# A change to a kernel

A Trainium2 kernel in raw Bass. Each change is traced through the code before it is run; then its result is given, and at the end why.

## The inputs

From the reference program:

~~~python
kernel_name = 'mk_decoder_postln_d2_seqx_r8_d598a5'
~~~

The reference program's inputs, by name, type and shape:

~~~text
x: float32 [32, 128, 128]
ctx_1024: float32 [32, 128, 128]
L0_attn_Wq: float32 [128, 128]
L0_attn_bq: float32 [128]
L0_attn_Wk: float32 [128, 128]
L0_attn_bk: float32 [128]
L0_attn_Wv: float32 [128, 128]
L0_attn_bv: float32 [128]
L0_attn_Wo: float32 [128, 128]
L0_attn_bo: float32 [128]
L0_attn_dist_scale: float32 []
L0_attn_W1: float32 [128, 512]
L0_attn_b1: float32 [512]
L0_attn_W2: float32 [512, 128]
L0_attn_b2: float32 [128]
L0_attn_ln1_g: float32 [128]
L0_attn_ln1_b: float32 [128]
L0_attn_ln2_g: float32 [128]
L0_attn_ln2_b: float32 [128]
L0_xattn_Wq: float32 [128, 128]
L0_xattn_bq: float32 [128]
L0_xattn_Wk: float32 [128, 128]
L0_xattn_bk: float32 [128]
L0_xattn_Wv: float32 [128, 128]
L0_xattn_bv: float32 [128]
L0_xattn_Wo: float32 [128, 128]
L0_xattn_bo: float32 [128]
L0_ffn_Wg: float32 [8, 128]
L0_ffn_W1: float32 [8, 256, 128]
L0_ffn_b1: float32 [8, 256]
L0_ffn_W2: float32 [8, 256, 128]
L0_ffn_b2: float32 [8, 256]
L0_ffn_W3: float32 [8, 128, 256]
L0_ffn_b3: float32 [8, 128]
L1_attn_w_qkv: float32 [128, 384]
L1_attn_w_proj: float32 [128, 128]
L1_attn_b_proj: float32 [128]
L1_xattn_Wi: float32 [128, 128]
L1_xattn_bi: float32 [128]
L1_xattn_Wg: float32 [128, 128]
L1_xattn_bg: float32 [128]
L1_xattn_A: float32 [128, 128]
L1_xattn_Bm: float32 [128, 128]
L1_xattn_Wo: float32 [128, 128]
L1_xattn_bo: float32 [128]
L1_xattn_decay: float32 [1, 16, 1]
L1_ffn_switch_w: float32 [128, 8]
L1_ffn_switch_b: float32 [8]
L1_ffn_w1: float32 [8, 128, 512]
L1_ffn_b1: float32 [8, 512]
L1_ffn_w2: float32 [8, 512, 128]
L1_ffn_b2: float32 [8, 128]
~~~

## The kernel

This version passes the check below. Parts that the changes do not touch are left out, as marked.

~~~python
from contextlib import ExitStack
import numpy as np
import concourse.bass as bass
from concourse import mybir
F32 = mybir.dt.float32
BF16 = mybir.dt.bfloat16
I32 = mybir.dt.int32
U32 = mybir.dt.uint32
ACT = mybir.ActivationFunctionType
ALU = mybir.AluOpType
AX = mybir.AxisListType
P = 128
BATCH = 32
SLOTS = 4
TURNS = BATCH // SLOTS
HEADS = 16
DH = P // HEADS
G = 4
VC = 32
SCALE = float(np.float32(1.0) / np.sqrt(np.float32(DH)))
EPS = 1e-5
MASKED = -1e30
WINDOW = 64
EXPERTS = 8
# ... lines 25 to 30 left out
class Chain:
    def __init__(self, eng, sem, turn, per_turn):
        self.eng, self.sem, self.turn, self.per_turn, self.count = eng, sem, turn, per_turn, 0
    def mark(self, ins):
        ins.then_inc(self.sem, 1)
        self.count += 1
        return self.sem, self.turn * self.per_turn + self.count
    def wait(self, step):
        self.eng.wait_ge(*step)
    def close(self):
        assert self.count == self.per_turn, f"per_turn should be {self.count}"
LEAD = 8
def give_leads(eng, ctx):
    for sem in ctx.led:
        eng.sem_inc(sem, LEAD)
class Phase(ExitStack):
# ... lines 47 to 50 left out
    def sem(self, name, lead=0):
        self.sems.append(self.nc.alloc_semaphore(name))
        if lead:
            self.led.append(self.sems[-1])
        return self.sems[-1]
# ... lines 56 to 58 left out
def stand_alone(eng, c):
    eng.sem_inc(c["stood"], 1)
def bcast(ap, n):
    return ap.unsqueeze(2).to_broadcast([ap.shape[0], ap.shape[1], n])
def repeat(ap, n):
    return ap.unsqueeze(1).to_broadcast([ap.shape[0], n, ap.shape[1]])
def tile_of(big, n):
    return big[:, bass.ds(n, 1), :].rearrange("p o a -> p (o a)")
def dram_tile(d, n):
    return d[bass.ds(n, 1)].rearrange("o p a -> (o p) a")
# ... lines 69 to 73 left out
ROWS = tuple((n, P) for n in ("a_bv", "a_bo", "a_b2", "ln1_g", "ln1_b", "ln2_g", "ln2_b", "x_bv", "x_bo", "l_bo")) + (
    ("iota8", EXPERTS), ("row_base", EXPERTS), ("gate1_b", EXPERTS), ("iota_tiles", TILES0), ("ds_col", 1))
PARTS = 4
def load_constants(nc, ctx, d):
    c = dict()
    loads = []
    def sb(name, shape, dt=F32):
        return ctx.enter_context(nc.sbuf_tensor("c_" + name, shape, dt))
# ... lines 82 to 88 left out
    for k in range(PARTS):
        part = slice(k * n // PARTS, (k + 1) * n // PARTS)
        loads.append((matrices[:, part], d["matrices"][:, part]))
    rows, n = packed("rows", ROWS)
    loads.append((rows[:], d["rows"].partition_broadcast(P)))
    c["a_w2"] = c["a_w2"].rearrange("p (k n) -> p k n", n=P)
    c["bias0"] = sb("bias0", [P, HEADS, P])
    loads.append((c["bias0"][:], d["head_mask"].partition_broadcast(P)))
    c["nds"] = sb("nds", [P, 1])
    c["zeros"] = sb("zeros", [P, P])
# ... lines 99 to 104 stand in the diff
    with Phase(nc) as inner:
        loaded = inner.sem("constants_loaded")
        nds_ready = inner.sem("nds_ready")
        made = inner.sem("constants_made")
        block = inner.enter_context(nc.Block())
        @block.sync
        def _(sp):
            for tile, src in loads[0::2]:
                sp.dma_start(tile, src).then_inc(loaded, 16)
        @block.scalar
        def _(act):
            for tile, src in loads[1::2]:
                act.dma_start(tile, src).then_inc(loaded, 16)
        @block.vector
        def _(dve):
            nc.vector.memset(c["zeros"][:], 0.0)
            nc.vector.memset(c["one_row"][:], 1.0)
            nc.vector.memset(c["ones"][:], 1.0)
# ... lines 123 to 128 stand in the diff
            dve.wait_ge(nds_ready, 1)
            nc.vector.scalar_tensor_tensor(out=c["bias0"][:], in0=repeat(c["dist"][:], HEADS), scalar=c["nds"][:],
                                           in1=c["bias0"][:], op0=ALU.mult, op1=ALU.add).then_inc(made, 1)
            dve.wait_ge(made, 1)
    return c
def attention_buffers(nc, ctx, tag, ps, rope=False):
    def sb(name, shape):
        return [ctx.enter_context(nc.sbuf_tensor(f"{tag}_{name}{s}", shape, F32)) for s in range(SLOTS)]
    def sem(name, lead=0):
        return ctx.sem(f"{tag}_{name}", lead)
    b = dict(ps=ps, **{name: sem(name) for name in (
        "k_done", "k_rotated", "qv_done", "k_ready", "v_ready", "scores_done", "scores_biased", "max_ready", "probs_ready",
        "probs_transposed", "probs_t_ready", "mixed", "mix_back", "rsum_ready",
        "mix_scaled", "mix_transposed", "mixT_ready", "attn_done")})
    b["mix_copied"] = [sem("mix_copied_even"), sem("mix_copied_odd")]
    b["qm"] = sb("q_by_place", [P, G, P])
    b["kg"] = sb("k_by_group", [P, G, P])
    b["va"] = sb("values", [P, HEADS, VC])
    if rope:
        b["turned"] = sb("q_k_turned", [P, 2, P])
    b["sc"] = sb("scores", [P, G, P])
    b["nmax"] = sb("neg_max", [P, G])
    b["pr"] = sb("probs", [P, G, P])
    b["pt"] = sb("probs_t", [P, G * P])
    b["ot"] = sb("mix_t", [P, G * P])
    b["rs"] = sb("rsum", [P, HEADS])
    b["mix"] = sb("mix", [P, P])
    b["mixT"] = sb("mixT", [P, P])
# ... lines 157 to 161 left out
        nc.tensor.matmul(b["ps"]["x"][s][:, 0:P], lhsT=w["wk"][:], rhs=src[s], start=True, stop=True)\
            .then_inc(b["k_done"], 1)
def pe_queries(nc, pe, b, w, q_src, kv_src, ready):
    for s in range(SLOTS):
# ... lines 166 to 172 left out
            nc.tensor.matmul(bank_y[:, 0:P], lhsT=w["wq"][:], rhs=q_src[s], start=True, stop=True)
            v = bank_y[:, P:2 * P]
        nc.tensor.matmul(v, lhsT=kv_src[s], rhs=w["wv"][:], start=True, stop=True).then_inc(b["qv_done"], 1)
def act_keys(nc, act, b, w, m):
    for s in range(SLOTS):
        act.wait_ge(b["k_rotated" if w["rope"] else "k_done"], m * SLOTS + (s + 1))
        src = b["turned"][s][:, 1, :] if w["rope"] else b["ps"]["x"][s][:, 0:P]
        for g in range(G):
            last = nc.scalar.activation(b["kg"][s][:, g, :], src, ACT.Identity, bias=w["bk_by_group"][:, g:g + 1],
                                        scale=w["mask_k"][:, g:g + 1])
        last.then_inc(b["k_ready"], 1)
def dve_queries(nc, dve, b, w, m, chain, slots=range(SLOTS)):
    for s in slots:
        dve.wait_ge(b["qv_done"], m * SLOTS + (s + 1))
        bank_x, bank_y = b["ps"]["x"][s], b["ps"]["y"][s]
        if w["rope"]:
            both = bank_y[:].rearrange("p (a u) -> p a u", u=P)
            nc.vector.tensor_tensor(b["pr"][s][:, 0:2, :], both[:, 0:2, :], repeat(w["cos"][:], 2), ALU.mult)
            step = chain.mark(nc.vector.tensor_tensor(b["pr"][s][:, 2:4, :], both[:, 2:4, :], repeat(w["sin"][:], 2), ALU.mult))
            chain.wait(step)
            nc.vector.tensor_tensor(b["turned"][s][:], b["pr"][s][:, 0:2, :], b["pr"][s][:, 2:4, :], ALU.add)\
                .then_inc(b["k_rotated"], 1)
            nc.vector.tensor_copy(b["va"][s][:, :, 0:DH], bank_x[:, 0:P].rearrange("p (h d) -> p h d", d=DH))
# ... lines 196 to 201 left out
            nc.vector.tensor_tensor(b["va"][s][:, :, 0:DH], bank_y[:, P:2 * P].rearrange("p (h d) -> p h d", d=DH),
                                    w["bv"][:].rearrange("p (h d) -> p h d", d=DH), ALU.add).then_inc(b["v_ready"], 1)
def pe_attention(nc, pe, b, w, m, first=None, first_mix=None, beside=None):
    bank_x, bank_y = b["ps"]["x"], b["ps"]["y"]
    def mix(j, s):
# ... lines 207 to 214 left out
    def scores(j, s):
# ... lines 216 to 222 left out
    def turn(j, s):
        pe.wait_ge(b["probs_ready"], m * UNITS + (SLOTS * j + s + 1))
        for g in range(G):
            last = nc.tensor.transpose(bank_x[s][:, g * P:(g + 1) * P], b["pr"][s][:, g, :], w["ident"][:])
        last.then_inc(b["probs_transposed"], 1)
# ... lines 228 to 241 left out
            last = nc.tensor.transpose(bank_x[s][:, j * P:(j + 1) * P], b["ot"][s][:, j * P:(j + 1) * P], w["ident"][:])
# ... lines 243 to 245 left out
        nc.tensor.transpose(bank_y[s][:, 0:P], b["mix"][s][:], w["ident"][:]).then_inc(b["mix_transposed"], 1)
    for s in range(SLOTS):
        pe.wait_ge(b["mixT_ready"], m * SLOTS + (s + 1))
        nc.tensor.matmul(bank_y[s][:, P:2 * P], lhsT=b["mixT"][s][:], rhs=w["wo"][:],
                         start=True, stop=True).then_inc(b["attn_done"], 1)
def act_attention(nc, act, b, m, beside=None):
    for k in range(UNITS + 1):
        if k < UNITS:
            s = k % SLOTS
            act.wait_ge(b["max_ready"], m * UNITS + (k + 1))
            for g in range(G):
                last = nc.scalar.activation(b["pr"][s][:, g, :], b["sc"][s][:, g, :], ACT.Exp,
                                            bias=b["nmax"][s][:, g:g + 1], scale=1.0)
# ... lines 259 to 273 left out
def dve_attention(nc, dve, b, w, m, chain, beside=None):
    for k in range(UNITS):
        j, s = k // SLOTS, k % SLOTS
        dve.wait_ge(b["scores_done"], m * UNITS + (k + 1))
        bias = w["bias"][:, G * j:G * j + G, :] if w["bias_by_head"] else repeat(w["bias"][:], G)
        nc.vector.tensor_tensor(b["sc"][s][:], b["ps"]["x"][s][:].rearrange("p (g u) -> p g u", g=G), bias,
                                ALU.add).then_inc(b["scores_biased"], 1)
        dve.wait_ge(b["scores_biased"], m * UNITS + (k + 1))
        nc.vector.tensor_reduce(b["nmax"][s][:], b["sc"][s][:], AX.X, ALU.max, negate=True)\
# ... lines 283 to 287 left out
        nc.vector.tensor_copy(b["ot"][s][:], b["ps"]["y"][s][:]).then_inc(b["mix_copied"][1], 1)
    for s in range(SLOTS):
        dve.wait_ge(b["mix_back"], m * SLOTS + (s + 1))
        mixed = b["ps"]["x"][s][:].rearrange("p (h c) -> p h c", c=VC)
        nc.vector.reciprocal(b["rs"][s][:], mixed[:, :, DH]).then_inc(b["rsum_ready"], 1)
        mixed = b["ps"]["x"][s][:].rearrange("p (j g c) -> p j g c", c=VC, j=G)
        dve.wait_ge(b["rsum_ready"], m * SLOTS + (s + 1))
        nc.vector.tensor_tensor(b["mix"][s][:].rearrange("p (g j d) -> p j g d", g=G, j=G), mixed[:, :, :, 0:DH],
                                b["rs"][s][:].rearrange("p (j g) -> p j g", g=G).unsqueeze(3).to_broadcast([P, G, G, DH]),
                                ALU.mult).then_inc(b["mix_scaled"], 1)
def norm_buffers(nc, ctx, tag, c):
    def sb(name, shape):
        return ctx.enter_context(nc.sbuf_tensor(f"{tag}_{name}", shape, F32))
    return dict(c=c, stats=[sb(f"stats{s}", [P, 6]) for s in range(SLOTS)], mv=sb("mean_var", [P, SLOTS, 2]),
                ve=sb("var_eps", [P, SLOTS]), rstd=sb("rstd", [P, SLOTS]),
                var_ready=ctx.sem(f"{tag}_var_ready"), rstd_ready=ctx.sem(f"{tag}_rstd_ready"))
def dve_norm_begin(nc, dve, n, chain, src, src_step, gain=None):
    steps = list(src_step)
    for s in range(SLOTS):
        chain.wait(steps[s])
        steps[s] = chain.mark(nc.vector.bn_stats(n["stats"][s][:], src[s]))
# ... lines 309 to 311 left out
        steps[s] = chain.mark(nc.vector.bn_aggr(n["mv"][:, s, :], n["stats"][s][:]))
    chain.wait(steps[-1])
    nc.vector.tensor_scalar_add(n["ve"][:], n["mv"][:, :, 1], EPS).then_inc(n["var_ready"], 1)
# ... lines 315 to 319 left out
def dve_norm_end(nc, dve, n, chain, index, src, steps, dst, offset=None, free=None, done=None):
    steps = list(steps)
    dve.wait_ge(n["rstd_ready"], index + 1)
    for s in range(SLOTS):
        if free:
            free(s)
        if offset:
            chain.wait(steps[s])
            ins = nc.vector.scalar_tensor_tensor(out=dst[s], in0=src[s], scalar=n["rstd"][:, s:s + 1], in1=offset[s],
                                                 op0=ALU.mult, op1=ALU.add)
        else:
            ins = nc.vector.tensor_scalar(dst[s], src[s], n["mv"][:, s, 0:1], n["rstd"][:, s:s + 1],
                                          ALU.subtract, ALU.mult)
# ... lines 333 to 338 left out
def dve_norm(nc, dve, n, chain, index, src, src_step, dst, affine=None, free=None, done=None):
    gain, offset = affine or (None, None)
    steps = dve_norm_begin(nc, dve, n, chain, src, src_step, gain)
    return dve_norm_end(nc, dve, n, chain, index, src, steps, dst, offset, free, done)
def pool_norm(nc, pool, n, c, index):
    pool.wait_ge(n["var_ready"], index + 1)
    nc.gpsimd.tensor_tensor(n["rstd"][:], n["ve"][:], c["minus_half"][:], ALU.pow).then_inc(n["rstd_ready"], 1)
def banks(nc, ctx, tag):
    def by_slot(name):
        return [ctx.enter_context(nc.psum_tensor(f"{tag}_bank_{name}{s}", [P, 512], F32)) for s in range(SLOTS)]
    return dict(x=by_slot("x"), y=by_slot("y"))
LOGITS, COUNTS = 2, 3
def route_buffers(nc, ctx, tag, picks):
    def sb(name, shape, dt=F32):
        return ctx.enter_context(nc.sbuf_tensor(f"{tag}_{name}", shape, dt))
    def sem(name, lead=0):
        return ctx.sem(f"{tag}_{name}", lead)
    return dict(picks=picks, logits=sb("logits", [P, SLOTS, EXPERTS]), top=sb("top", [P, SLOTS, 8]),
                at=sb("at", [P, SLOTS, 8], U32), at_f=sb("at_f", [P, SLOTS, 8]),
                hot=[sb(f"hot{q}", [P, SLOTS, EXPERTS]) for q in range(picks)],
                any=sb("any", [P, SLOTS, EXPERTS], BF16), place=sb("place", [P, SLOTS, EXPERTS]),
                put=[sb(f"put{q}", [P, SLOTS, EXPERTS]) for q in range(picks)],
                row_u=sb("row_u", [P, SLOTS, picks], U32), gap=sb("gap", [P, SLOTS, EXPERTS]),
# ... lines 362 to 367 left out
        last = nc.tensor.matmul(bank[LOGITS][:, s * EXPERTS:(s + 1) * EXPERTS], lhsT=xT[s], rhs=gate[:],
                                start=True, stop=True)
# ... lines 370 to 374 left out
        for before in range(s):
# ... lines 376 to 388 left out
        step = chain.mark(nc.vector.tensor_copy(r["logits"][:], logits))
    else:
        step = chain.mark(nc.vector.tensor_tensor(r["logits"][:], logits, repeat(gate_bias[:], SLOTS), ALU.add))
    chain.wait(step)
    stand_alone(dve, c)
    steps = [chain.mark(nc.vector.max(r["top"][:, s, :], r["logits"][:, s, :])) for s in range(SLOTS)]
# ... lines 395 to 397 left out
        step = chain.mark(nc.vector.max_index(r["at"][:, s, :], r["top"][:, s, :], r["logits"][:, s, :]))
# ... lines 399 to 403 left out
        step = chain.mark(nc.vector.tensor_tensor(r["hot"][q][:], repeat(c["iota8"][:], SLOTS),
                                                  r["at_f"][:, :, q:q + 1].to_broadcast(wide), ALU.is_equal))
# ... lines 406 to 453 left out
        def sb(name, shape, dt=F32):
            return [ctx.enter_context(nc.sbuf_tensor(f"e_{name}{s}", shape, dt)) for s in range(SLOTS)]
        def sem(name, lead=0):
            return ctx.sem("e_" + name, lead)
# ... lines 458 to 487 left out
            def load(i, s):
                sp.dma_start(xin[s][:], dram_tile(d["x"], i * SLOTS + s)).then_inc(x_loaded[s], 16)
                sp.dma_start(cin[s][:], dram_tile(d["ctx"], i * SLOTS + s)).then_inc(x_loaded[s], 16)
# ... lines 491 to 514 left out
            def front(i):
                for s in range(SLOTS):
                    pe.wait_ge(x_loaded[s], i * 32 + 32)
                    nc.tensor.transpose(ps["x"][s][:, 0:P], xin[s][:], c["ident"][:])
                    nc.tensor.transpose(ps["x"][s][:, P:2 * P], cin[s][:], c["ident"][:]).then_inc(x_transposed, 1)
                pe_keys(nc, pe, b, wa, xT, lambda s: pe.wait_ge(xT_ready, i * SLOTS + (s + 1)))
                pe_queries(nc, pe, b, wa, xT, xT, lambda s: pe.wait_ge(cross_joined, LEAD + i * SLOTS))
# ... lines 522 to 564 left out
            def front(i):
                for s in range(SLOTS):
                    act.wait_ge(x_transposed, i * SLOTS + (s + 1))
                    act.wait_ge(ctx_saved[s], LEAD + i * 16)
                    nc.scalar.activation(xc[s][:], ps["x"][s][:, 0:2 * P], ACT.Copy).then_inc(xT_ready, 1)
                act_keys(nc, act, b, wa, i * 2)
# ... lines 571 to 672 left out
        def sb(name, shape, dt=F32):
            return ctx.enter_context(nc.sbuf_tensor(f"{tag}_{name}", shape, dt))
        def sem(name, lead=0):
            return ctx.sem(f"{tag}_{name}", lead)
# ... lines 677 to 737 left out
    def sb(name, shape):
        return ctx.enter_context(nc.sbuf_tensor(name + tag, shape, F32))
# ... lines 740 to 747 left out
def phase_experts(nc, c, keep, kept, e, tag, gated, sorted_rows, out_rows, loaded):
    with Phase(nc) as ctx:
        def sb(name, shape, dt=F32):
            return [ctx.enter_context(nc.sbuf_tensor(f"{tag}_{name}{s}", shape, dt)) for s in range(SLOTS)]
        def sem(name, lead=0):
            return ctx.sem(f"{tag}_{name}", lead)
# ... lines 754 to 765 left out
        tiles = kept["tiles"]
# ... lines 767 to 773 left out
        def _(sp):
            give_leads(sp, ctx)
            def load(i, k):
                if not (isinstance(i, int) and i * SLOTS + k < SLOTS):
                    sp.wait_ge(rows_transposed, i * SLOTS + (k - SLOTS + 1))
                row = sp.value_load(kept["tile_row"][0:1, bass.ds(i * SLOTS + k, 1)], min_val=0,
                                    max_val=EXPERTS * REGION - P)
                sp.dma_start(rows[k % SLOTS][:], sorted_rows[bass.ds(row, P), :]).then_inc(rows_loaded[k % SLOTS], 16)
# ... lines 782 to 796 left out
        def _(pe):
            def turned(i, k):
# ... lines 799 to 848 left out
        def _(dve):
# ... lines 850 to 856 left out
            def gated_by(i, k):
                if gated:
                    dve.wait_ge(act_ready, i * SLOTS + (k + 1))
                    nc.vector.tensor_tensor(h[k % SLOTS][:, 0:FF0], h[k % SLOTS][:, 0:FF0], pre[k % SLOTS][:, FF0:2 * FF0],
                                            ALU.mult).then_inc(h_ready, 1)
# ... lines 862 to 903 left out
            def turn(i):
                for s in range(SLOTS):
                    act.wait_ge(pre_ready, i * SLOTS + (s + 1))
                    if gated:
                        nc.scalar.activation(h[s][:, 0:FF0], pre[s][:, 0:FF0], ACT.Silu).then_inc(act_ready, 1)
                    else:
                        nc.scalar.activation(h[s][:], pre[s][:], ACT.Gelu_apprx_tanh).then_inc(h_ready, 1)
# ... lines 911 to 913 left out
def gather_buffers(nc, ctx, tag, picks, sets=1):
    def sb(name, shape, dt=F32):
        return [ctx.enter_context(nc.sbuf_tensor(f"{tag}_{name}{h}", shape, dt)) for h in range(sets)]
    return dict(picks=picks, rows=sb("g_rows", [P, SLOTS, picks], U32), weights=sb("g_weights", [P, SLOTS, picks]),
                y=[[[ctx.enter_context(nc.sbuf_tensor(f"{tag}_g_y{h}_{q}_{s}", [P, P], F32)) for s in range(SLOTS)]
                    for q in range(picks)] for h in range(sets)],
                rows_ready=ctx.sem(f"{tag}_g_rows_ready"),
                gathered=[[ctx.sem(f"{tag}_g_gathered{h}_{s}") for s in range(SLOTS)] for h in range(sets)])
def pool_gather(nc, pool, g, c, kept, turn, src, h=0):
    nc.gpsimd.tensor_copy(g["weights"][h][:], kept["weights"][:, bass.ds(turn * SLOTS, SLOTS), :])
    nc.gpsimd.tensor_copy(g["rows"][h][:], kept["out_rows"][:, bass.ds(turn * SLOTS, SLOTS), :]).then_inc(g["rows_ready"], 1)
    pool.wait_ge(g["rows_ready"], turn + 1)
    stand_alone(pool, c)
    for s in range(SLOTS):
        for q in range(g["picks"]):
# ... lines 929 to 1110 stand in the diff
    with Phase(nc) as ctx:
        def sb(name, shape, dt=F32):
            return ctx.enter_context(nc.sbuf_tensor("n_" + name, shape, dt))
        def sem(name, lead=0):
            return ctx.sem("n_" + name, lead)
        gates, drive = sb("gates", [P, P, BATCH]), sb("drive", [P, P, BATCH])
        wi, wg, wa, wb = (sb(n, [P, P]) for n in ("wi", "wg", "wa", "wb"))
        bi, bg, decay = (sb(n, [P, 1]) for n in ("bi", "bg", "decay"))
        squares = sb("squares", [P, BATCH, P])
        mem, kept, inp, gate, part, blend = ([sb(f"{n}{k}", [P, CHUNK * P]) for k in range(2)]
                                                 for n in ("mem", "kept", "inp", "gate", "part", "blend"))
        gated = [sb(f"gated{k}", [P, BATCH]) for k in range(2)]
        pi, pg, pc = ([ctx.enter_context(nc.psum_tensor(f"n_{n}{k}", [P, 512], F32)) for k in range(2)]
# ... lines 1124 to 1138 left out
        def _(sp):
# ... lines 1140 to 1144 left out
            for k in range(CHUNKS):
                sp.dma_start(squares[:, k * CHUNK:(k + 1) * CHUNK, :],
                             scr["ctxT"][k * CHUNK:(k + 1) * CHUNK].rearrange("b p t -> p b t")).then_inc(ctx_loaded[k], 16)
        @block.vector
        def _(dve):
            nc.vector.memset(gated[0][:], 0.0).then_inc(gated_ready, 1)
            dve.wait_ge(w_loaded, 16 * 7)
            def memory(k):
# ... lines 1153 to 1161 left out
                nc.vector.tensor_tensor(kept[k % 2][:], mem[k % 2][:],
                                        xT_all[:, k * CHUNK:(k + 1) * CHUNK, :].rearrange("p b t -> p (b t)"),
                                        ALU.mult).then_inc(kept_ready, 1)
            def blended(k):
# ... lines 1166 to 1168 left out
                nc.vector.tensor_tensor(part[k % 2][:], gate[k % 2][:], inp[k % 2][:], ALU.mult).then_inc(part_ready, 1)
# ... lines 1170 to 1280 left out
        def sb(name, shape, dt=F32):
            return ctx.enter_context(nc.sbuf_tensor(f"p_{name}", shape, dt))
        def sem(name, lead=0):
            return ctx.sem("p_" + name, lead)
# ... lines 1285 to 1351 left out
            def turn(i):
                act.wait_ge(x6_transposed, i + 1)
                nc.scalar.activation(x6T[:].rearrange("p s t -> p (s t)"), x6_bank[:], ACT.Copy).then_inc(x6T_ready, 1)
                act_route(nc, act, r, i)
# ... lines 1356 to 1408 left out
        def sb(name, shape, dt=F32):
            return [ctx.enter_context(nc.sbuf_tensor(f"f_{name}{s}", shape, dt)) for s in range(SLOTS)]
        def sem(name, lead=0):
            return ctx.sem("f_" + name, lead)
# ... lines 1413 to 1422 left out
            def load(i, h):
                for s in range(SLOTS):
                    sp.dma_start(x6[h][s][:], dram_tile(scr["x6"], i * SLOTS + s)).then_inc(x6_loaded[h][s], 16)
# ... lines 1426 to 1444 left out
            def gather(i, h):
                pool_gather(nc, pool, g, c, keep["route1"], i, scr["expert_out1"], h)
# ... lines 1447 to 1532 left out
    def sb(name, shape, dt=F32):
        return ctx.enter_context(nc.sbuf_tensor("keep_" + name, shape, dt))
# ... lines 1535 to 1568 left out
def kernel(**inputs):
# ... lines 1570 to 1573 left out
    dram = {name: nc.dram_tensor("in_" + name, a.shape, mybir.dt.from_np(a.dtype), kind="ExternalInput").ap()
# ... lines 1575 to 1579 left out
~~~

## The check

Each version is built for the chip and then run in the instruction-level simulator with its race detector on. The run must end, and the outputs must be finite and agree with the reference within bounds. A version can fail by a data race, a semaphore race, a deadlock, NaN or inf, wrong values, a read of memory that it has not written, or a refusal by the build. The simulator fills memory that was never written with NaN and refuses most reads of bytes that still belong to an earlier tile.

## Change 1, to the kernel above

~~~diff
--- before.py
+++ after.py
@@ -99,6 +99,9 @@
     c["one_row"] = sb("one_row", [P, EXPERTS])
     c["tri"] = sb("tri", [P, P], BF16)
     c["ones"] = sb("ones", [P, P], BF16)
+    c["ident_bf"] = sb("ident_bf", [P, P], BF16)
+    c["causal_bf"] = sb("causal_bf", [P, P], BF16)
+    c["rope"] = sb("rope", [P, G, P])
     c["minus_half"] = sb("minus_half", [P, SLOTS])
     c["a_bk_by_group"], c["x_bk_by_group"] = sb("a_bk_by_group", [P, G]), sb("x_bk_by_group", [P, G])
     c["stood"] = nc.alloc_semaphore("stood")
@@ -123,6 +126,10 @@
             nc.vector.memset(c["minus_half"][:], -0.5)
             dve.wait_ge(loaded, 16 * len(loads))
             nc.vector.tensor_copy(c["tri"][:], c["tri_f"][:])
+            nc.vector.tensor_copy(c["ident_bf"][:], c["ident"][:])
+            nc.vector.tensor_copy(c["causal_bf"][:], c["causal"][:])
+            nc.vector.tensor_copy(c["rope"][:, 0:2, :], repeat(c["cos"][:], 2))
+            nc.vector.tensor_copy(c["rope"][:, 2:4, :], repeat(c["sin"][:], 2))
             nc.vector.tensor_scalar(c["a_bk_by_group"][:], c["mask_k"][:], c["a_bk"][:], None, ALU.mult)
             nc.vector.tensor_scalar(c["x_bk_by_group"][:], c["mask_k"][:], c["x_bk"][:], None, ALU.mult)
             nc.vector.tensor_scalar_mul(c["nds"][:], c["ds_col"][:], -SCALE).then_inc(nds_ready, 1)
@@ -929,182 +936,275 @@
             nc.gpsimd.indirect_dma_start(out=g["y"][h][q][s][:], out_offset=None, in_=src,
                                          in_offset=bass.IndirectOffsetOnAxis(ap=g["rows"][h][:, s, q:q + 1], axis=0))\
                 .then_inc(g["gathered"][h][s], 16)
-LINKS3 = 24
+def due(tick, offset):
+    n, rest = divmod(tick - offset, G)
+    return n if rest == 0 and 0 <= n < BATCH else None
+def ring(nc, ctx, name, shape, n, dt=F32):
+    return [ctx.enter_context(nc.sbuf_tensor(f"{name}_{k}", shape, dt)) for k in range(n)]
+UNITS_ALL = BATCH * G
 def phase_decode(nc, c, d, keep, scr, xT_all, experts1):
     with Phase(nc) as ctx:
-        def sb(name, shape, dt=F32):
-            return [ctx.enter_context(nc.sbuf_tensor(f"d_{name}{s}", shape, dt)) for s in range(SLOTS)]
-        def sem(name, lead=0):
-            return ctx.sem("d_" + name, lead)
-        ps = banks(nc, ctx, "d")
-        b = attention_buffers(nc, ctx, "d", ps, rope=True)
-        nrm = norm_buffers(nc, ctx, "d", c)
-        g = gather_buffers(nc, ctx, "d", 2)
-        w = dict(wq=c["l_wq"], wqp=c["l_wqp"], wk=c["l_wk"], wkp=c["l_wkp"], wv=c["l_wv"], wo=c["l_wo"], bias=c["causal"], bk_by_group=c["zeros"],
-                  bias_by_head=False, rope=True, ident=c["ident"], mask_q=c["mask_q"], mask_k=c["mask_k"],
-                  cos=c["cos"], sin=c["sin"])
-        x3, sub4, x4, x4T, x4_bo = sb("x3", [P, P]), sb("sub4", [P, P]), sb("x4", [P, P]), sb("x4T", [P, P]), sb("x4_bo", [P, P])
-        sub5, x5 = sb("sub5", [P, P]), sb("x5", [P, P])
-        x3_loaded = [sem(f"x3_loaded{s}") for s in range(SLOTS)]
-        joined, x4_ready, x4_transposed, x4T_ready = sem("joined"), sem("x4_ready"), sem("x4_transposed"), sem("x4T_ready")
-        x4_bo_ready, attn_joined = sem("x4_bo_ready"), sem("attn_joined", LEAD)
-        x5_ready, x5_transposed, x5T_ready = sem("x5_ready"), sem("x5_transposed"), sem("x5T_ready")
-        dve_step, first_step, buffers_set = sem("dve_step"), sem("first_step"), sem("buffers_set")
+        def sem(name):
+            return ctx.sem("d_" + name)
+        def tiles(name, shape, n=2):
+            return ring(nc, ctx, "d_" + name, shape, n)
+        def bank(name):
+            return ctx.enter_context(nc.psum_tensor(f"d_bank_{name}", [P, 512], F32))
+        route = keep["route0"]
+        quad = ctx.enter_context(nc.psum_tensor("d_bank_scores", [P, G, 512], F32))
+        turned_bank, mix_bank, vec_bank, act_bank = bank("turned"), bank("mix"), bank("vec"), bank("act")
+        y = [tiles("first", [P, P], 4), tiles("second", [P, P], 4)]
+        x3, sub4, x4, x4T, x4_bo = (tiles("x3", [P, P], 4), tiles("sub4", [P, P]), tiles("x4", [P, P]), tiles("x4T", [P, P]),
+                                    tiles("x4_bo", [P, P], 5))
+        halves, qk, k_place, va = (tiles("halves", [P, G, P]), tiles("q_k_rotated", [P, 2, P]), tiles("k_by_place", [P, G, P]),
+                                   tiles("values", [P, HEADS, VC], 3))
+        nmax, sc, pr, pt = tiles("neg_max", [P, G]), tiles("scores", [P, G, P]), tiles("probs", [P, G, P]), tiles("probs_t", [P, G * P])
+        ot, rs, mix, mixT = tiles("mix_t", [P, G * P]), tiles("rsum", [P, HEADS]), tiles("mix", [P, P]), tiles("mixT", [P, P])
+        sub5, x5 = tiles("sub5", [P, P]), tiles("x5", [P, P])
+        stats, mv = tiles("stats", [P, 6], 4), tiles("mean_var", [P, 2], 8)
+        ve, rstd = tiles("var_eps", [P, 1], 8), tiles("rstd", [P, 1], 8)
+        x3_loaded, gathered = [sem(f"x3_loaded{k}") for k in range(4)], [sem(f"gathered{k}") for k in range(4)]
+        joined4, x4_ready, x4_transposed, x4T_ready, x4_bo_ready = (
+            sem("joined4"), sem("x4_ready"), sem("x4_transposed"), sem("x4T_ready"), sem("x4_bo_ready"))
+        qk_done, v_done, halves_ready, v_ready, rotated, k_ready = (
+            sem("qk_done"), sem("v_done"), sem("halves_ready"), sem("v_ready"), sem("rotated"), sem("k_ready"))
+        scores_done, max_ready, shifted, probs_ready, probs_turned, probs_t_ready, mixed = (
+            sem("scores_done"), sem("max_ready"), sem("shifted"), sem("probs_ready"), sem("probs_turned"), sem("probs_t_ready"),
+            sem("mixed"))
+        mix_copied, mix_back, rsum_ready, mix_scaled, mix_turned, mixT_ready, attn_done = (
+            sem("mix_copied"), sem("mix_back"), sem("rsum_ready"), sem("mix_scaled"), sem("mix_turned"), sem("mixT_ready"),
+            sem("attn_done"))
+        joined5, x5_ready, x5_turned, x5T_ready = sem("joined5"), sem("x5_ready"), sem("x5_turned"), sem("x5T_ready")
+        var4_ready, rstd4_ready, var5_ready, rstd5_ready = (sem("var4_ready"), sem("rstd4_ready"), sem("var5_ready"),
+                                                            sem("rstd5_ready"))
+        links, buffers_set = sem("links"), sem("buffers_set")
         block = ctx.enter_context(nc.Block())
+        FIRST, LAST = -17, UNITS_ALL + 15
+        TICKS = range(FIRST, LAST)
         @block.sync
         def _(sp):
-            give_leads(sp, ctx)
-            def load(i):
-                for s in range(SLOTS):
-                    sp.dma_start(x3[s][:], dram_tile(scr["x3"], i * SLOTS + s)).then_inc(x3_loaded[s], 16)
-            load(0)
-            sp.wait_ge(joined, SLOTS)
+            def load(b):
+                if b >= 4:
+                    sp.wait_ge(joined4, b - 3)
+                sp.dma_start(x3[b % 4][:], dram_tile(scr["x3"], b)).then_inc(x3_loaded[b % 4], 16)
+            for b in range(4):
+                load(b)
+            sp.wait_ge(joined4, 1)
             load_experts(sp, keep, experts1, d, ("s_w1", "s_w2", "s_b1", "s_b2"))
-            with sp.Fori(0, TURNS - 1) as i:
-                sp.wait_ge(joined, i * SLOTS + SLOTS)
-                load(i + 1)
+            for b in range(4, BATCH):
+                load(b)
         @block.gpsimd
         def _(pool):
-            def gather(i):
-                pool_gather(nc, pool, g, c, keep["route0"], i, scr["expert_out0"])
-            def with_bias(i):
-                for s in range(SLOTS):
-                    pool.wait_ge(x4_ready, i * SLOTS + (s + 1))
-                    pool.wait_ge(attn_joined, LEAD + i * SLOTS)
-                    nc.gpsimd.tensor_tensor(x4_bo[s][:], x4[s][:], c["l_bo"][:], ALU.add).then_inc(x4_bo_ready, 1)
-            gather(0)
-            pool_norm(nc, pool, nrm, c, 0)
-            with_bias(0)
-            pool.wait_ge(joined, SLOTS)
-            stand_alone(pool, c)
-            gather(1)
-            with pool.Fori(0, TURNS - 1) as i:
-                pool_norm(nc, pool, nrm, c, i * 2 + 1)
-                pool.wait_ge(joined, i * SLOTS + 2 * SLOTS)
-                stand_alone(pool, c)
-                gather(i + 2)
-                pool_norm(nc, pool, nrm, c, i * 2 + 2)
-                with_bias(i + 1)
-            pool_norm(nc, pool, nrm, c, 2 * TURNS - 1)
-            for s in range(SLOTS):
-                pool.wait_ge(g["gathered"][0][s], 32 * (TURNS + 1))
+            def gather(b):
+                if b >= 4:
+                    pool.wait_ge(joined4, b - 3)
+                for q in range(2):
+                    nc.gpsimd.indirect_dma_start(out=y[q][b % 4][:], out_offset=None, in_=scr["expert_out0"],
+                                                 in_offset=bass.IndirectOffsetOnAxis(ap=route["out_rows"][:, b, q:q + 1], axis=0))\
+                        .then_inc(gathered[b % 4], 16)
+            for tick in TICKS:
+                if (b := due(tick, -8)) is not None:
+                    pool.wait_ge(var4_ready, b + 1)
+                    nc.gpsimd.tensor_tensor(rstd[b % 4][:], ve[b % 4][:], c["minus_half"][:, 0:1], ALU.pow)\
+                        .then_inc(rstd4_ready, 1)
+                if (b := due(tick, 9)) is not None:
+                    pool.wait_ge(var5_ready, b + 1)
+                    nc.gpsimd.tensor_tensor(rstd[4 + b % 4][:], ve[4 + b % 4][:], c["minus_half"][:, 0:1], ALU.pow)\
+                        .then_inc(rstd5_ready, 1)
+                if (b := due(tick, -3)) is not None:
+                    pool.wait_ge(halves_ready, b + 1)
+                    nc.gpsimd.tensor_tensor(qk[b % 2][:], halves[b % 2][:, 0:2, :], halves[b % 2][:, 2:4, :], ALU.add)\
+                        .then_inc(rotated, 1)
+                    pool.wait_ge(rotated, b + 1)
+                    nc.gpsimd.tensor_tensor(k_place[b % 2][:], repeat(qk[b % 2][:, 1, :], G), bcast(c["mask_q"][:], P), ALU.mult)\
+                        .then_inc(k_ready, 1)
+                if (b := due(tick, -6)) is not None:
+                    pool.wait_ge(x4_ready, b + 1)
+                    if b >= 5:
+                        pool.wait_ge(joined5, b - 4)
+                    nc.gpsimd.tensor_tensor(x4_bo[b % 5][:], x4[b % 2][:], c["l_bo"][:], ALU.add).then_inc(x4_bo_ready, 1)
+                if (b := due(tick, -17)) is not None:
+                    gather(b)
         @block.tensor
         def _(pe):
-            def front(i):
-                for s in range(SLOTS):
-                    pe.wait_ge(x4_ready, i * SLOTS + (s + 1))
-                    nc.tensor.transpose(ps["x"][s][:, 0:P], x4[s][:], c["ident"][:]).then_inc(x4_transposed, 1)
-                def ready(s):
-                    pe.wait_ge(x4T_ready, i * SLOTS + (s + 1))
-                    pe.wait_ge(attn_joined, LEAD + i * SLOTS)
-                pe_queries(nc, pe, b, w, [t[:] for t in x4T], [t[:] for t in x4T], ready)
-            def x5_turned(i, s, after_front):
-                pe.wait_ge(x5_ready, i * SLOTS + (s + 1))
-                if after_front:
-                    pe.wait_ge(b["v_ready"], i * SLOTS + (SLOTS + s + 1))
-                nc.tensor.transpose(ps["y"][s][:, 0:P], x5[s][:], c["ident"][:]).then_inc(x5_transposed, 1)
-            def turn(i, first, last):
-                if first:
-                    pe_attention(nc, pe, b, w, i)
-                else:
-                    pe_attention(nc, pe, b, w, i, first_mix=lambda s: pe.wait_ge(x5T_ready, (i - 1) * SLOTS + (s + 1)),
-                                 beside=lambda k: k < SLOTS and x5_turned(i - 1, k, True))
-                if not last:
-                    front(i + 1)
+            def mask(b, g):
+                nc.tensor.matmul(quad[:, g, :], lhsT=c["ident_bf"][:], rhs=repeat(c["causal_bf"][:], G), start=True, stop=False)
+            def scores(b):
+                pe.wait_ge(k_ready, b + 1)
+                for g in range(G):
+                    rows = slice(32 * g, 32 * g + 32)
+                    last = nc.tensor.matmul(quad[:, g, :], lhsT=qk[b % 2][rows, 0, :],
+                                            rhs=k_place[b % 2][rows, :, :].rearrange("p j u -> p (j u)"), start=False, stop=True)
+                last.then_inc(scores_done, 1)
+            def turn(u):
+                pe.wait_ge(probs_ready, u + 1)
+                for j in range(G):
+                    last = nc.tensor.transpose(turned_bank[:, j * P:(j + 1) * P], pr[u % 2][:, j, :], c["ident"][:])
+                last.then_inc(probs_turned, 1)
+            def weigh(u):
+                b, g = divmod(u, G)
+                pe.wait_ge(probs_t_ready, u + 1)
+                if g == 0:
+                    pe.wait_ge(v_ready, b + 1)
+                    if b:
+                        pe.wait_ge(mix_copied, b)
+                for j in range(G):
+                    last = nc.tensor.matmul(mix_bank[32 * j:32 * j + VC, g * P:(g + 1) * P], lhsT=va[b % 3][:, G * g + j, :],
+                                            rhs=pt[u % 2][:, j * P:(j + 1) * P], start=True, stop=True)
+                last.then_inc(mixed, 1)
             pe.wait_ge(buffers_set, 2)
-            front(0)
-            turn(0, True, False)
-            with pe.Fori(0, TURNS - 2) as i:
-                turn(i + 1, False, False)
-            turn(TURNS - 1, False, True)
-            for s in range(SLOTS):
-                x5_turned(TURNS - 1, s, False)
+            for g in range(G):
+                mask(0, g)
+            for tick in TICKS:
+                b, g = divmod(tick, G)
+                if 1 <= tick <= UNITS_ALL:
+                    weigh(tick - 1)
+                if g == G - 1 and 0 <= b + 1 < BATCH:
+                    if b >= 0:
+                        for bank in range(G):
+                            pe.wait_ge(shifted, b * G + bank + 1)
+                            mask(b + 1, bank)
+                    scores(b + 1)
+                if 0 <= tick < UNITS_ALL:
+                    turn(tick)
+                if (n := due(tick, 13)) is not None:
+                    pe.wait_ge(x5_ready, n + 1)
+                    if n + 5 <= BATCH:
+                        pe.wait_ge(v_ready, n + 5)
+                    else:
+                        pe.wait_ge(mixT_ready, min(n + 2, BATCH))
+                    nc.tensor.transpose(act_bank[:, 0:P], x5[n % 2][:], c["ident"][:]).then_inc(x5_turned, 1)
+                if (n := due(tick, 5)) is not None:
+                    pe.wait_ge(mix_copied, n + 1)
+                    if n + 3 <= BATCH:
+                        pe.wait_ge(halves_ready, n + 3)
+                    else:
+                        pe.wait_ge(joined5, n)
+                    for k in range(G):
+                        last = nc.tensor.transpose(vec_bank[:, k * P:(k + 1) * P], ot[n % 2][:, k * P:(k + 1) * P], c["ident"][:])
+                    last.then_inc(mix_back, 1)
+                if (n := due(tick, 6)) is not None:
+                    pe.wait_ge(mix_scaled, n + 1)
+                    if n >= 2:
+                        pe.wait_ge(x5T_ready, n - 1)
+                    else:
+                        pe.wait_ge(v_ready, n + 3)
+                    nc.tensor.transpose(act_bank[:, 0:P], mix[n % 2][:], c["ident"][:]).then_inc(mix_turned, 1)
+                if (n := due(tick, 7)) is not None:
+                    pe.wait_ge(mixT_ready, n + 1)
+                    nc.tensor.matmul(vec_bank[:, 0:P], lhsT=mixT[n % 2][:], rhs=c["l_wo"][:], start=True, stop=True)\
+                        .then_inc(attn_done, 1)
+                if (n := due(tick, -5)) is not None:
+                    pe.wait_ge(x4_ready, n + 1)
+                    if n >= 3:
+                        pe.wait_ge(mixT_ready, n - 2)
+                    elif n:
+                        pe.wait_ge(v_ready, n)
+                    nc.tensor.transpose(act_bank[:, 0:P], x4[n % 2][:], c["ident"][:]).then_inc(x4_transposed, 1)
+                if (n := due(tick, -4)) is not None:
+                    pe.wait_ge(x4T_ready, n + 1)
+                    if n >= 3:
+                        pe.wait_ge(joined5, n - 2)
+                    elif n:
+                        pe.wait_ge(halves_ready, n)
+                    for k, name in enumerate(("l_wq", "l_wk", "l_wqp", "l_wkp")):
+                        last = nc.tensor.matmul(vec_bank[:, k * P:(k + 1) * P], lhsT=c[name][:], rhs=x4T[n % 2][:],
+                                                start=True, stop=True)
+                    last.then_inc(qk_done, 1)
+                    nc.tensor.matmul(act_bank[:, 0:P], lhsT=x4T[n % 2][:], rhs=c["l_wv"][:], start=True, stop=True)\
+                        .then_inc(v_done, 1)
         @block.scalar
         def _(act):
-            def front(i):
-                for s in range(SLOTS):
-                    act.wait_ge(x4_transposed, i * SLOTS + (s + 1))
-                    nc.scalar.activation(x4T[s][:], ps["x"][s][:, 0:P], ACT.Copy).then_inc(x4T_ready, 1)
-                act_keys(nc, act, b, w, i)
-            def x5T_kept(i, s):
-                act.wait_ge(x5_transposed, i * SLOTS + (s + 1))
-                nc.scalar.activation(tile_of(xT_all, i * SLOTS + s), ps["y"][s][:, 0:P], ACT.Copy).then_inc(x5T_ready, 1)
-            def turn(i, first, last):
-                act_attention(nc, act, b, i, None if first else lambda k: k < SLOTS and x5T_kept(i - 1, k))
-                if not last:
-                    front(i + 1)
-            front(0)
-            turn(0, True, False)
-            with act.Fori(0, TURNS - 2) as i:
-                turn(i + 1, False, False)
-            turn(TURNS - 1, False, True)
-            for s in range(SLOTS):
-                x5T_kept(TURNS - 1, s)
+            for tick in TICKS:
+                if (b := due(tick, -3)) is not None:
+                    act.wait_ge(v_done, b + 1)
+                    act.wait_ge(buffers_set, 2)
+                    nc.scalar.activation(va[b % 3][:, :, 0:DH], act_bank[:, 0:P].rearrange("p (h d) -> p h d", d=DH), ACT.Copy)\
+                        .then_inc(v_ready, 1)
+                if (b := due(tick, 14)) is not None:
+                    act.wait_ge(x5_turned, b + 1)
+                    nc.scalar.activation(xT_all[:, b, :], act_bank[:, 0:P], ACT.Copy).then_inc(x5T_ready, 1)
+                if (b := due(tick, 7)) is not None:
+                    act.wait_ge(mix_turned, b + 1)
+                    nc.scalar.activation(mixT[b % 2][:], act_bank[:, 0:P], ACT.Copy).then_inc(mixT_ready, 1)
+                if (b := due(tick, -4)) is not None:
+                    act.wait_ge(x4_transposed, b + 1)
+                    nc.scalar.activation(x4T[b % 2][:], act_bank[:, 0:P], ACT.Copy).then_inc(x4T_ready, 1)
+                if 0 <= tick < UNITS_ALL:
+                    act.wait_ge(shifted, tick + 1)
+                    nc.scalar.activation(pr[tick % 2][:], sc[tick % 2][:], ACT.Exp).then_inc(probs_ready, 1)
+                if 1 <= tick <= UNITS_ALL:
+                    act.wait_ge(probs_turned, tick)
+                    nc.scalar.activation(pt[(tick - 1) % 2][:], turned_bank[:], ACT.Copy).then_inc(probs_t_ready, 1)
+                if (b := due(tick, 4)) is not None:
+                    act.wait_ge(mixed, G * b + G)
+                    nc.scalar.activation(ot[b % 2][:], mix_bank[:], ACT.Copy).then_inc(mix_copied, 1)
             act.wait_ge(x5T_ready, BATCH)
         @block.vector
         def _(dve):
-            for s in range(SLOTS):
-                last = nc.vector.memset(b["va"][s][:], 0.0)
+            for k in range(3):
+                last = nc.vector.memset(va[k][:], 0.0)
             last.then_inc(buffers_set, 1)
             dve.wait_ge(buffers_set, 1)
-            for s in range(SLOTS):
-                last = nc.vector.memset(b["va"][s][:, :, DH:DH + 1], 1.0)
+            for k in range(3):
+                last = nc.vector.memset(va[k][:, :, DH:DH + 1], 1.0)
             last.then_inc(buffers_set, 1)
-            sub4_all, sub5_all = [t[:] for t in sub4], [t[:] for t in sub5]
-            def first_expert(i, chain, s):
-                dve.wait_ge(x3_loaded[s], i * 16 + 16)
-                dve.wait_ge(g["gathered"][0][s], i * 32 + 32)
-                return chain.mark(nc.vector.scalar_tensor_tensor(
-                    out=sub4[s][:], in0=g["y"][0][0][s][:], scalar=g["weights"][0][:, s, 0:1], in1=x3[s][:],
-                    op0=ALU.mult, op1=ALU.add))
-            def second_expert(i, chain, step, s):
-                chain.wait(step)
-                nc.vector.scalar_tensor_tensor(
-                    out=sub4[s][:], in0=g["y"][0][1][s][:], scalar=g["weights"][0][:, s, 1:2], in1=sub4[s][:],
-                    op0=ALU.mult, op1=ALU.add).then_inc(joined, 1)
-                return joined, i * SLOTS + (s + 1)
-            def x4_made(i, chain, index, steps):
-                def x4_free(s):
-                    if not isinstance(i, int):
-                        dve.wait_ge(x4_bo_ready, i * SLOTS)
-                dve_norm_end(nc, dve, nrm, chain, index, sub4_all, steps, [t[:] for t in x4], free=x4_free,
-                             done=(x4_ready, i, 0))
-            def turn(i, last):
-                chain = Chain(dve, dve_step, i, LINKS3)
-                steps = [None] * SLOTS
-                def next_x4(k):
-                    nonlocal steps
-                    if 2 <= k < 2 + SLOTS:
-                        steps[k - 2] = first_expert(i + 1, chain, k - 2)
-                    elif 2 + SLOTS <= k < 2 + 2 * SLOTS:
-                        steps[k - 2 - SLOTS] = second_expert(i + 1, chain, steps[k - 2 - SLOTS], k - 2 - SLOTS)
-                    elif k == 2 + 2 * SLOTS:
-                        steps = dve_norm_begin(nc, dve, nrm, chain, sub4_all, steps)
-                    elif k == 4 + 2 * SLOTS:
-                        x4_made(i + 1, chain, i * 2 + 1, steps)
-                dve_attention(nc, dve, b, w, i, chain, None if last else next_x4)
-                joins = []
-                for s in range(SLOTS):
-                    dve.wait_ge(b["attn_done"], i * SLOTS + (s + 1))
-                    dve.wait_ge(x4_bo_ready, i * SLOTS + (s + 1))
-                    nc.vector.tensor_tensor(sub5[s][:], ps["y"][s][:, P:2 * P], x4_bo[s][:], ALU.add).then_inc(attn_joined, 1)
-                    joins.append((attn_joined, LEAD + i * SLOTS + (s + 1)))
-                joins = dve_norm_begin(nc, dve, nrm, chain, sub5_all, joins)
-                if not last:
-                    dve_queries(nc, dve, b, w, i + 1, chain)
-                dve_norm_end(nc, dve, nrm, chain, 2 * TURNS - 1 if last else i * 2 + 2, sub5_all, joins,
-                             [t[:] for t in x5], done=(x5_ready, i, 0))
-                if not last:
-                    chain.close()
-            chain = Chain(dve, first_step, 0, 0)
-            steps = [first_expert(0, chain, s) for s in range(SLOTS)]
-            steps = [second_expert(0, chain, steps[s], s) for s in range(SLOTS)]
-            steps = dve_norm_begin(nc, dve, nrm, chain, sub4_all, steps)
-            x4_made(0, chain, 0, steps)
-            dve_queries(nc, dve, b, w, 0, chain)
-            with dve.Fori(0, TURNS - 1) as i:
-                turn(i, False)
-            turn(TURNS - 1, True)
+            chain = Chain(dve, links, 0, 0)
+            def statistics(k, src, slot, ready):
+                chain.wait(chain.mark(nc.vector.bn_stats(stats[k][:], src)))
+                chain.wait(chain.mark(nc.vector.bn_aggr(mv[slot][:], stats[k][:])))
+                nc.vector.tensor_scalar_add(ve[slot][:], mv[slot][:, 1:2], EPS).then_inc(ready, 1)
+            for tick in TICKS:
+                if (b := due(tick, 8)) is not None:
+                    dve.wait_ge(attn_done, b + 1)
+                    dve.wait_ge(x4_bo_ready, b + 1)
+                    nc.vector.tensor_tensor(sub5[b % 2][:], vec_bank[:, 0:P], x4_bo[b % 5][:], ALU.add).then_inc(joined5, 1)
+                    dve.wait_ge(joined5, b + 1)
+                    statistics(2 + b % 2, sub5[b % 2][:], 4 + b % 4, var5_ready)
+                if (b := due(tick, -3)) is not None:
+                    dve.wait_ge(qk_done, b + 1)
+                    if b >= 2:
+                        dve.wait_ge(rotated, b - 1)
+                    nc.vector.tensor_tensor(halves[b % 2][:], vec_bank[:].rearrange("p (a u) -> p a u", u=P), c["rope"][:],
+                                            ALU.mult).then_inc(halves_ready, 1)
+                if 0 <= tick < UNITS_ALL:
+                    b, g = divmod(tick, G)
+                    dve.wait_ge(scores_done, b + 1)
+                    bank = quad[:, g, :].rearrange("p (j u) -> p j u", j=G)
+                    nc.vector.tensor_reduce(nmax[tick % 2][:], bank, AX.X, ALU.max, negate=True).then_inc(max_ready, 1)
+                    dve.wait_ge(max_ready, tick + 1)
+                    if tick >= 2:
+                        dve.wait_ge(probs_ready, tick - 1)
+                    nc.vector.tensor_tensor(sc[tick % 2][:], bank, bcast(nmax[tick % 2][:], P), ALU.add).then_inc(shifted, 1)
+                if (b := due(tick, 6)) is not None:
+                    dve.wait_ge(mix_back, b + 1)
+                    nc.vector.reciprocal(rs[b % 2][:], vec_bank[:].rearrange("p (h c) -> p h c", c=VC)[:, :, DH])\
+                        .then_inc(rsum_ready, 1)
+                    dve.wait_ge(rsum_ready, b + 1)
+                    nc.vector.tensor_tensor(mix[b % 2][:].rearrange("p (h d) -> p h d", d=DH),
+                                            vec_bank[:].rearrange("p (h c) -> p h c", c=VC)[:, :, 0:DH],
+                                            bcast(rs[b % 2][:], DH), ALU.mult).then_inc(mix_scaled, 1)
+                if (b := due(tick, 10)) is not None:
+                    dve.wait_ge(rstd5_ready, b + 1)
+                    nc.vector.tensor_scalar(x5[b % 2][:], sub5[b % 2][:], mv[4 + b % 4][:, 0:1], rstd[4 + b % 4][:],
+                                            ALU.subtract, ALU.mult).then_inc(x5_ready, 1)
+                if (b := due(tick, -9)) is not None:
+                    dve.wait_ge(x3_loaded[b % 4], (b // 4) * 16 + 16)
+                    dve.wait_ge(gathered[b % 4], (b // 4) * 32 + 32)
+                    chain.wait(chain.mark(nc.vector.scalar_tensor_tensor(
+                        out=sub4[b % 2][:], in0=y[0][b % 4][:], scalar=route["weights"][:, b, 0:1], in1=x3[b % 4][:],
+                        op0=ALU.mult, op1=ALU.add)))
+                    nc.vector.scalar_tensor_tensor(
+                        out=sub4[b % 2][:], in0=y[1][b % 4][:], scalar=route["weights"][:, b, 1:2], in1=sub4[b % 2][:],
+                        op0=ALU.mult, op1=ALU.add).then_inc(joined4, 1)
+                    dve.wait_ge(joined4, b + 1)
+                    statistics(b % 2, sub4[b % 2][:], b % 4, var4_ready)
+                if (b := due(tick, -7)) is not None:
+                    dve.wait_ge(rstd4_ready, b + 1)
+                    if b >= 2:
+                        dve.wait_ge(x4_bo_ready, b - 1)
+                    nc.vector.tensor_scalar(x4[b % 2][:], sub4[b % 2][:], mv[b % 4][:, 0:1], rstd[b % 4][:],
+                                            ALU.subtract, ALU.mult).then_inc(x4_ready, 1)
 CHUNK = 4
 CHUNKS = BATCH // CHUNK
 def phase_recurrent(nc, c, d, scr, xT_all, states):
~~~

### Trace

1. The diff, in order.
- Constants: adds `ident_bf` and `causal_bf` (BF16 [P, P]) and `rope` [P, G, P], filled by four vector copies after `loaded`.
- Helpers: `due`, `ring`, `UNITS_ALL` = 128. `LINKS3` goes.
- `phase_decode` buffers: rings of 2, 3, 4, 5 or 8 tiles. PSUM is `quad` (4 banks) plus `turned_bank`, `mix_bank`, `vec_bank` and `act_bank`.
- sync: x3 loads per batch element behind `joined4`.
- gpsimd: gathers straight from `route`, two pow ops, rotation, `k_place`, `x4_bo`. `pool_gather` and its `stand_alone` go.
- tensor: mask matmul then K=32 scores; turn, weigh, and users of `vec_bank` and `act_bank`.
- scalar: evacuates `act_bank`, `turned_bank`, `mix_bank`; Exp.
- vector: softmax shift, norms, expert sums.

2. Space and constants. `quad` is 4 × 2 KiB per partition, plus four single banks: 8 banks, exactly PSUM. In SBUF, sets of four mostly become sets of two. The constant copies follow `dve.wait_ge(loaded, 16 * len(loads))`, and the decode phase starts after that block. Each new name is written before use.

3. Do the scores accumulate correctly? `mask(b, g)` has `start=True` over the whole bank g, then the group-g scores matmul has `start=False`. The Trainium skill's PSUM page states that the first sets the written bits and the second adds. Each bank holds one group. Scores for rows 32g..32g+31 start at partitions 0, 32, 64, 96, and each row tile has its own bank. Head 4g+j lands in bank g, columns j. `weigh` puts it at partitions 32j, columns gP; after the transpose it is column (4g+j)·32, matching `"p (h c)"`. The contents of `mask_q`, including where SCALE sits, are in left-out lines.

4. Tick order for deadlock. FIRST = -17 serves `gather(0)`; the last tick is 142, and the last x5 evacuation is at 14+124 = 138. First element: gather -17, joined4 -9, pow -8, x4 -7, x4 transpose -5, qk/v -4, halves and k_place -3, scores(0) at tick -1 (`divmod(-1, 4)` = (-1, 3)). Middle, b=10: mask(11, bank) at tick 43 waits for `shifted` up to 44, made by vector at tick 43 from scores already issued at 39. `scores(11)` needs `k_ready` 12, gpsimd tick 41, fed by qk at 40. The chain ot 4n+4, mix_back 4n+5, mix 4n+6, mixT and attn 4n+7, joined5 4n+8 points forward, or inside one tick without a cycle. No deadlock appears.

5. Softmax rings. `turn(u)` overwrites `turned_bank` after `weigh(u-1)` waited for `probs_t_ready` u. Exp(u) overwrites `pr[u%2]` after scalar waited for `probs_turned` u-1. `sc` is guarded by `probs_ready` tick-1. `quad` is rewritten only after `shifted` for that bank. `mix_bank` is guarded by `mix_copied` b. All ordered.

6. Other rings. `va` holds 3: va(b) is written after `v_done` b+1 (tick 4b-4), and its old reader `weigh(4(b-3)+3)` was at tick 4b-8. x5(b), vector tick 4b+10, follows `attn_done` b+1 from tensor tick 4b+7, after the old tile's transpose at 4b+5. `x4_bo` holds 5 and waits for `joined5` b-4. y and x3 wait for `joined4` b-3, the count after element b-4 was consumed; gathered counts are 32 per round. These close.

7. `vec_bank`, written by qk (4n-4), mix_back (4n+5), attn (4n+7).
- mix_back(n) follows qk(n+2): waits `halves_ready` n+3. For n=30, 31 the predecessor is attn(n-1): waits `joined5` n. Correct.
- qk(n≥3) follows attn(n-3): `joined5` n-2. For n=1, 2 it follows qk(n-1): `halves_ready` n.
- attn(n) follows mix_back(n): `mixT_ready` n+1 implies `mix_scaled` n+1.
The bank is guarded to the end.

8. `act_bank`, written by x5 (4n+13), mix (4n+6), x4 (4n-5), v (4n-4).
- x4(n≥3) follows mix(n-3): `mixT_ready` n-2. x4(1) and x4(2) follow v(n-1): `v_ready` n.
- v(n) follows x4(n): `x4T_ready` n+1.
- mix(n≥2) follows x5(n-2): `x5T_ready` n-1. mix(0) and mix(1) follow v(n+2): `v_ready` n+3.
- x5(n≤27) follows v(n+4): `v_ready` n+5.
- x5(28) follows mix(29): `mixT_ready` 30. x5(29) follows mix(30): 31. x5(30), tick 133, follows mix(31), tick 130: 32.
- x5(31), tick 137: no mix(32) exists. The predecessor in the bank is x5(30), tick 133. `min(n + 2, BATCH)` gives `mixT_ready` 32, already met before x5(30) itself.

9. Does anything else order the scalar read of x5(30) before the x5(31) transpose? The read is `nc.scalar.activation(xT_all[:, b, :], act_bank[:, 0:P], ...)` with b=30, raising `x5T_ready` to 31. The tensor queue waits on `x5T_ready` only in the mix turn, at most for 31-1 = 30, which covers x5(29). The other wait for x5(31) is `x5_ready` 32. That comes from vector after `rstd5_ready` 32, from gpsimd after `var5_ready` 32, from vector after `attn_done` 32 and `x4_bo_ready` 32. `attn_done` 32 rests on mixT(31), scalar tick 131, ahead of the x5(30) read at scalar tick 134. No path leaves that read. The only wait above 30 on `x5T_ready` is the scalar engine's own final one.

10. Could timing hide it? After x5(30) is transposed, vector still has a sum, statistics, a gpsimd pow and the normalisation before x5(31), so the scalar copy would probably be finished. That is delay, not a dependency. Both accesses touch `act_bank[:, 0:P]`, one writing and one reading, and the engines are independent.

11. The removed `stand_alone` calls: their purpose is not shown, and all values in the new loops are static. None of the new gpsimd operands is in PSUM. No build refusal shows in the printed lines.

12. Weighing. Arithmetic, head layout and progress hold as far as printed. The one hole is the tail of `act_bank`: the last x5 transpose writes a bank whose previous contents the scalar engine may still be reading, and no semaphore orders the two on any schedule. The expected failure is a data race report near the end of the decode phase; the chance left is that the detector only sees overlap in time.

Verdict before the run: it fails with a data race (chance of passing: 19 in 100).

### Result

The version failed with a data race.

~~~text
PsumBankConflict: PSUM bank conflict (core 0): PE WRITE(d_bank_act) and the earlier Activation READ(d_bank_act) both use PSUM bank 7, partitions 0-31, and nothing orders them: the earlier instruction is Activation instruction #2322 and engine PE is only synchronized with Activation instructions through #2321.
Prior Instruction I-8695 : ACT Activation wait:S[d_x5_turned]>=31 out=[dt.float32@xT_all_set+3840:[[4096, 128], [1, 128]]] in=[dt.float32@d_bank_act_set:[[512, 128], [1, 128]], 0, 1, 0] func=ActivationFunctionType.Copy  update:S[d_x5T_ready]++1
Current Instruction I-7831 :  PE Matmult wait:S[d_mixT_ready]>=32 out=[dt.float32@d_bank_act_set:[[512, 128], [1, 128]]] in=[dt.float32@c_matrices_set:[[3745, 128], [1, 128]], dt.float32@d_x5_1_set:[[128, 128], [1, 128]]] start_tensor_calc=True stop_tensor_calc=True is_transpose=True tile_size=(128, 128) tile_position=(0, 0)  update:S[d_x5_turned]++1
~~~

## Trying a fix

Step 9 found this fault. PE instruction I-7831, the `x5[31]` transpose, waits only for `d_mixT_ready` 32, while Activation I-8695, #2322, still reads `d_bank_act` for element 30 after `d_x5_turned` 31. That read raises `x5T_ready` to 31, so the last transpose must wait for count n.

~~~diff
--- before.py
+++ after.py
@@ -1074,4 +1074,6 @@
                     else:
                         pe.wait_ge(mixT_ready, min(n + 2, BATCH))
+                        if n == BATCH - 1:
+                            pe.wait_ge(x5T_ready, n)
                     nc.tensor.transpose(act_bank[:, 0:P], x5[n % 2][:], c["ident"][:]).then_inc(x5_turned, 1)
                 if (n := due(tick, 5)) is not None:
~~~

For n = 31 the tensor queue now waits for `x5T_ready` 31, raised by the scalar copy of element 30 at tick 134, which needs only `x5_turned` 31 from tensor tick 133. The wait stands at tick 137, so it adds no cycle. Elements 28 to 30 already follow a `mixT` copy. The remaining risk is a fault that this report hid, in a later phase or in values resting on left-out lines. Chance of passing: 82 in 100.

The patched version passed the check.

The run confirms that `x5T_ready` 31 closes the reported pair, and the check reports no other fault; the patched version was not run on a chip. It cures the fault and gives up only an overlap inside one bank that was never safe. "Waits only for `d_mixT_ready` 32" fits the `wait:` field that the message prints for I-7831; in the code `pe.wait_ge(x5_ready, n + 1)`, which asks for 32, stands before the transpose too, and step 9 shows that it does not order the read. The kept `mixT_ready` wait is redundant for element 31.

## Why change 1 failed

Accesses by two engines to one PSUM bank and quadrant must be ordered; here the tensor write must wait for the scalar copy of the element before. The rule comes from the Trainium skill's PSUM page: a TensorE write and a ScalarE read in one bank and quadrant at once raise an error and can return wrong data. A chip has the same hole; no run shows whether the two would overlap in time there. Before the change, the last four transposes each had a bank, `ps["y"][s]`.

The trace in hindsight. The forecast of a data race was right. Step 8 decided it, with "no mix(32) exists", and step 9 ruled out other paths. The run also settles step 12's doubt that the detector might see only overlap in time.

Step 10 is wrong to say that the vector engine "still has" its work to do after element 30's transpose: the vector sum for element 31 waits for `attn_done` 32, whose matmul is issued at tick 131, before element 30's transpose at 133, so that work may run before or beside the transpose. Step 2's phase order and step 3's scale and mask contents rest on left-out lines; the purpose of `stand_alone`, in step 11, is not shown. The patched version's pass bears out the guards that steps 7 and 8 listed for the other turns of the two banks, as far as this check sees.

To carry over. When several users take turns in one PSUM bank in an unrolled pipeline, list the bank's previous user for each element, the first and the last ones above all; a clamped count such as `min(n + 2, BATCH)` may name an event already waited for, not the latest reader.
